# A change to a kernel

A Trainium2 kernel in Tile for eight cores. Each change is traced through the code before it is run; then its result is given, and at the end why.

## The inputs

From the reference program:

~~~python
kernel_name = 'mk_prb_d1_jaxref_r4_046dae'
~~~

The reference program's inputs, by name, type and shape, before any split over the cores:

~~~text
L0_attn_hidden_states: bfloat16 [2, 1024, 1024]
L0_attn_Wqkv: bfloat16 [3072, 1024]
L0_attn_q_ln_w: bfloat16 [1024]
L0_attn_q_ln_b: bfloat16 [1024]
L0_attn_k_ln_w: bfloat16 [1024]
L0_attn_k_ln_b: bfloat16 [1024]
L0_attn_Wout: bfloat16 [1024, 1024]
L0_ffn_weight_real: bfloat16 [1024, 1024]
L0_ffn_bias: bfloat16 [1024]
~~~

## The kernel

This version passes the check below. Lines that stand in the diff are not repeated here, as marked.

~~~python
# ... lines 1 to 5 stand in the diff
AF = mybir.ActivationFunctionType
OP = mybir.AluOpType
AX = mybir.AxisListType
LN_EXP_SET = next(i for i, a in enumerate(act_sets.SETS) if a.name == "natural_log_exp_and_others")
P = 128
S = 1024
D = 1024
NB = 8
NCH = 4
HPC = 8
DT = 8
ISQ = 32.0 ** -0.5
# ... lines 18 to 23 stand in the diff
        "L0_attn_hidden_states": ("core_a", None, None),
        "L0_attn_Wout": (four, None),
        "L0_ffn_weight_real": (four, None),
        "L0_ffn_bias": (four,),
        "L0_attn_q_ln_w": (four,),
        "L0_attn_q_ln_b": (four,),
        "L0_attn_k_ln_w": (four,),
        "L0_attn_k_ln_b": (four,),
    }
def _split3(a):
    bf = ml_dtypes.bfloat16
    a = a.astype(np.float32)
    hi = a.astype(bf)
    r = a - hi.astype(np.float32)
    mid = r.astype(bf)
    lo = (r - mid.astype(np.float32)).astype(bf)
    return np.stack([hi, mid, lo], -1)
def _alibi_table():
    slopes = 2.0 ** (-(np.arange(1, 33, dtype=np.float32) * np.float32(0.25)))
    pos = np.arange(S, dtype=np.float32)
    t = np.zeros((8, P, NB, HPC, 3), ml_dtypes.bfloat16)
    for core in range(8):
        for h in range(HPC):
            t[core, :, :, h, :] = (
                _split3(np.float32(slopes[(core % 4) * HPC + h] / ISQ) * pos).reshape(NB, P, 3).transpose(1, 0, 2)
            )
    return t.reshape(8, P, NB * HPC * 3)
def _spread(tc, out, in_, stream):
    with tc.collective(replica_groups=GROUP8, shared_outs=[out], sems=1, stream=stream) as cc:
# ... lines 53 to 58 stand in the diff
    x = ins["L0_attn_hidden_states"]
    wqkv = ins["L0_attn_Wqkv"]
    pid = nc.sync.partition_id()
    grp = pid % 4
    pid_v = nc.vector.partition_id()
    base_v = (pid_v // 4) * 4
    col_v = (pid_v % 4) * 256
    pid_t = nc.tensor.partition_id()
    base_t = (pid_t // 4) * 4
    table = nc.inline_tensor(_alibi_table(), name="alibi_table")
    tri_d = nc.inline_tensor(
# ... lines 70 to 85 stand in the diff
        wraw = con.tile([P, 10, D], BF, name="wraw")
        xv = x[0].rearrange("(n p) d -> p n d", p=P)
# ... lines 88 to 114 stand in the diff
                in_=ins["L0_attn_" + nm][:].unsqueeze(0).broadcast_to([P, 256]),
            )
        load_x(4, 2)
# ... lines 118 to 126 stand in the diff
        nc.gpsimd.tensor_copy(pad[:, :, 1, :, 32:35], tab[:])
        nc.gpsimd.tensor_scalar(pad[:, :, 0, :, 35:38], tab[:], -1.0, None, OP.mult)
        epsb = con.tile([P, 1], F32, name="epsb")
        nc.vector.memset(epsb[:], EPS)
        nc.scalar.add_instruction(
            mybir.InstLoadActFuncSet(
                name=nc.get_next_instruction_name(), engine=mybir.EngineType.Activation,
                act_func_set_id=LN_EXP_SET, ins=[], outs=[],
            )
        )
        vaug = con.tile([P, NB, HPC, 33], BF, name="vaug")
        nc.gpsimd.memset(vaug[:], 1.0)
        xnT = con.tile([P, DT, S], BF, name="xnT")
# ... lines 140 to 371 stand in the diff
~~~

## The check

Each version is built for the chip and then run in the instruction-level simulator with its race detector on. The run must end, and the outputs must be finite and agree with the reference within bounds. A version can fail by a data race, a semaphore race, a deadlock, NaN or inf, wrong values, a read of memory that it has not written, or a refusal by the build. The simulator fills memory that was never written with NaN and refuses most reads of bytes that still belong to an earlier tile. Tile gives a tile its slot at its first write; tiles of one tag take their slots in the order in which the code first writes them, while other ready work may be reordered; a deadlock over slots is found when the kernel is built.

## Change 1, to the kernel above

~~~diff
--- before.py
+++ after.py
@@ -1,5 +1,6 @@
 import numpy as np
 import ml_dtypes
+from contextlib import ExitStack
 from concourse import act_sets, bass, mybir
 BF = mybir.dt.bfloat16
 F32 = mybir.dt.float32
@@ -18,6 +19,13 @@
 EPS = 1e-5
 MASK = -30000.0
 GROUP8 = [list(range(8))]
+ARRIVE = {
+    "x0": 2.8, "x1": 3.7, "w0": 4.5, "w1": 5.3, "w2": 6.1, "w3": 6.9, "x2": 8.5, "x3": 8.5, "tab": 9.0, "tri": 9.2,
+    "w4": 11.0, "w5": 11.0, "ln": 12.0, "x4": 13.6, "x5": 13.6, "x6": 15.2, "x7": 15.2, "w6": 16.8, "w7": 16.8,
+    "w8": 18.4, "w9": 18.4, "bias": 18.6,
+}
+URGENT = 20.0
+ACT_NORM = [False, False, False, False, True, True, True, True]
 def input_shard_spec():
     four = ("core_b", "hbm")
     return {
@@ -53,6 +61,67 @@
         (recv,) = cc.sems
         inc = cc.remote_dma_broadcast_einops(out, in_, remote_sem=recv, repeat="R p f -> S p R f")
         cc.wait_inc(recv, inc, acquire=[out])
+class Plan:
+    LAT = {"PE": 0.2, "ACT": 0.16, "DVE": 0.15, "POOL": 0.15, "DMA": 0.6, "LOAD": 0.1}
+    def __init__(self, slots):
+        self.ops = []
+        self.slots = slots
+    def add(self, eng, cost, fn=None, deps=(), acq=None, rel=(), bias=0.0):
+        engs = {eng: cost} if isinstance(eng, str) else dict(zip(eng, cost))
+        o = dict(engs=engs, fn=fn, deps=[d for d in deps if d is not None], acq=acq, rel=list(rel), bias=bias,
+                 n=len(self.ops), out=[])
+        for d in o["deps"]:
+            d["out"].append(o)
+        self.ops.append(o)
+        return o
+    def solve(self):
+        order = sorted(self.ops, key=lambda o: -o["n"])
+        for o in order:
+            tail = max((q["rank"] for q in o["out"]), default=0.0)
+            o["rank"] = tail + min(o["engs"].values()) + self.LAT[next(iter(o["engs"]))] + o["bias"]
+        free = {}
+        pool = {k: [0.0] * n for k, n in self.slots.items()}
+        wait = {o["n"]: len(o["deps"]) for o in self.ops}
+        cand = [o for o in self.ops if not o["deps"]]
+        for o in cand:
+            o["ready"] = 0.0
+        result = []
+        while cand:
+            best = None
+            for o in cand:
+                r = o["ready"]
+                if o["acq"]:
+                    if not pool[o["acq"]]:
+                        continue
+                    r = max(r, min(pool[o["acq"]]))
+                for e, cost in o["engs"].items():
+                    t = max(r, free.get(e, 0.0))
+                    key = (round(t, 3), -o["rank"], cost)
+                    if best is None or key < best[0]:
+                        best = (key, o, e, t, cost)
+            assert best, "no op can run"
+            _, o, e, t, cost = best
+            cand.remove(o)
+            o["eng"], o["t"], o["end"] = e, t, t + cost
+            free[e] = t + cost
+            if o["acq"]:
+                p = pool[o["acq"]]
+                p.remove(min(p))
+            for k in o["rel"]:
+                pool[k].append(t + cost + self.LAT[e])
+            result.append(o)
+            for q in o["out"]:
+                wait[q["n"]] -= 1
+                if wait[q["n"]] == 0:
+                    q["ready"] = max(d["end"] + (0.0 if d["eng"] == "PE" and "PE" in q["engs"] else self.LAT[d["eng"]]) for d in q["deps"])
+                    cand.append(q)
+        assert len(result) == len(self.ops)
+        result.sort(key=lambda o: (o["t"], o["n"]))
+        return result
+    def emit(self):
+        for o in self.solve():
+            if o["fn"]:
+                o["fn"](o["eng"])
 def kernel(tc, ins, outs):
     nc = tc.nc
     out = outs[0]
@@ -70,16 +139,15 @@
         np.tile(np.tril(np.full((P, P), MASK, np.float32), -1), (1, 2)).astype(ml_dtypes.bfloat16), name="tri_const"
     )
     ident_d = nc.inline_tensor(np.eye(P, dtype=ml_dtypes.bfloat16), name="ident_const")
-    from contextlib import ExitStack
     with ExitStack() as st:
         con = st.enter_context(tc.sbuf_pool(name="con", bufs=1))
         wk = st.enter_context(tc.sbuf_pool(name="wk", bufs=2))
         w2 = st.enter_context(tc.sbuf_pool(name="w2", bufs=2))
+        w3 = st.enter_context(tc.sbuf_pool(name="w3", bufs=3))
+        w8 = st.enter_context(tc.sbuf_pool(name="w8", bufs=8))
         w4 = st.enter_context(tc.sbuf_pool(name="w4", bufs=4))
-        pp = st.enter_context(tc.sbuf_pool(name="pp", bufs=8))
-        psS = st.enter_context(tc.psum_pool(name="psS", bufs=2))
-        psM = st.enter_context(tc.psum_pool(name="psM", bufs=2))
-        psT = st.enter_context(tc.psum_pool(name="psT", bufs=1))
+        pp = st.enter_context(tc.sbuf_pool(name="pp", bufs=6))
+        psM = st.enter_context(tc.psum_pool(name="psM", bufs=3))
         psO = st.enter_context(tc.psum_pool(name="psO", bufs=1))
         ident = con.tile([P, P], BF, name="ident")
         xs = con.tile([P, NB, D], BF, name="xs")
@@ -88,27 +156,32 @@
         wf = ins["L0_ffn_weight_real"]
         wo = ins["L0_attn_Wout"]
         lnb = con.tile([P, 2, 512], BF, name="lnb")
+        zero = con.tile([P, 512], BF, name="zero")
+        nc.vector.memset(zero[:], 0.0)
         pad = con.tile([P, NB, 2, HPC, 64], BF, name="pad")
         tab = con.tile([P, NB, HPC, 3], BF, name="tab")
         tri = con.tile([P, 2 * P], BF, name="tri")
-        bias = con.tile([1, 256], BF, name="bias")
+        biasb = con.tile([P, 256], BF, name="biasb")
+        part = con.tile([P, NB, 256], F32, name="part")
         def load_x(i, n):
             nc.sync.dma_start(out=xs[:, i:i + n, :], in_=xv[:, i:i + n, :])
-        def load_w(part):
+        def load_w(part, j, n):
             nc.sync.dma_start(
-                out=wraw[:, 2 * part:2 * part + 2, :],
-                in_=wqkv[bass.ds(grp * 256 + part * 1024, 256), :].rearrange("(j p) d -> p j d", p=P),
+                out=wraw[:, 2 * part + j:2 * part + j + n, :],
+                in_=wqkv[bass.ds(grp * 256 + part * 1024 + j * P, n * P), :].rearrange("(j p) d -> p j d", p=P),
             )
         load_x(0, 1)
         nc.sync.dma_start(out=ident[:], in_=ident_d[:, :])
         load_x(1, 1)
-        load_w(0)
-        load_w(1)
+        load_w(0, 0, 1)
+        load_w(0, 1, 1)
+        load_w(1, 0, 1)
+        load_w(1, 1, 1)
         load_x(2, 2)
         nc.sync.dma_start(out=tab[:].rearrange("p a h s -> p (a h s)"),
                           in_=table[bass.ds(pid, 1), :, :].rearrange("o p f -> (o p) f"))
         nc.sync.dma_start(out=tri[:], in_=tri_d[:, :])
-        load_w(2)
+        load_w(2, 0, 2)
         for t, nm in enumerate(("q_ln_w", "k_ln_w", "q_ln_b", "k_ln_b")):
             nc.sync.dma_start(
                 out=lnb[:, t // 2, (t % 2) * 256:(t % 2) * 256 + 256],
@@ -118,9 +191,7 @@
         load_x(6, 2)
         nc.sync.dma_start(out=wraw[:, 6:8, :], in_=wf.rearrange("(j p) d -> p j d", p=P))
         nc.sync.dma_start(out=wraw[:, 8:10, :], in_=wo.rearrange("(j p) d -> p j d", p=P))
-        nc.sync.dma_start(out=bias[:], in_=ins["L0_ffn_bias"][:].unsqueeze(0))
-        ones1 = con.tile([1, P], BF, name="ones1")
-        nc.gpsimd.memset(ones1[:], 1.0)
+        nc.sync.dma_start(out=biasb[:], in_=ins["L0_ffn_bias"][:].unsqueeze(0).broadcast_to([P, 256]))
         nc.gpsimd.memset(pad[:, :, :, :, 32:64].rearrange("p a t h d -> p (a t) h d"), 0.0)
         nc.gpsimd.memset(pad[:, :, 0, :, 32:35], 1.0)
         nc.gpsimd.memset(pad[:, :, 1, :, 35:40], 1.0)
@@ -140,232 +211,350 @@
         wT = con.tile([P, DT, 10 * P], BF, name="wT")
         QT = con.tile([P, 4, S], BF, name="QT")
         KT = con.tile([P, 4, S], BF, name="KT")
-        def evac(eng, dst, src):
-            if eng == "a":
+        T = {}
+        plan = Plan({"te": 4, "pm": 3, "sp": 2, "O": 1, "pt": 6, "xn": 4, "oall": 4, "allf": 3, "junk": 2, "nrm": 4, "osb": 4, "ot": 4, "fin": 4, "dma": 1})
+        add = plan.add
+        def load(n, at):
+            return add("LOAD", 0.0, None, (), None, ()), at
+        arrive = {}
+        def arrival(key, at):
+            o = add("LOAD:" + key, at)
+            plan.LAT["LOAD:" + key] = 0.1
+            arrive[key] = o
+        for k, at in ARRIVE.items():
+            arrival(k, at)
+        EV = ("DVE", "ACT")
+        EVC = (0.62, 0.92)
+        def copy_on(e, dst, src):
+            if e == "ACT":
                 nc.scalar.copy(dst, src)
             else:
                 nc.vector.tensor_copy(dst, src)
-        def weight(part, eng):
-            src = wraw[:, 2 * part:2 * part + 2, :]
-            if part == 3:
-                ws = wk.tile([P, 2, D], BF, name="wsc")
-                asum = wk.tile([P, 2], F32, name="asum")
-                for j in range(2):
-                    nc.scalar.activation(ws[:, j, :], src[:, j, :], AF.Abs, accum_out=asum[:, j:j + 1])
-                al = wk.tile([P, 2], F32, name="al")
-                nc.vector.tensor_scalar(al[:], asum[:], 1.0 / D, None, OP.mult)
-                sg = wk.tile([P, 2, D], BF, name="wsg")
-                nc.scalar.activation(sg[:], src, AF.Sign)
-                ws = wk.tile([P, 2, D], BF, name="wsc")
-                for j in range(2):
-                    nc.vector.tensor_scalar(ws[:, j, :], sg[:, j, :], al[:, j:j + 1], None, OP.mult)
-                src = ws[:]
-            tp = psS.tile([P, DT, 2, P], BF, name="sp")
-            for j in range(2):
+        def flip(key, src, dst, c0, deps, early, rel=()):
+            def pe(_):
+                pool, nm = (T["psE"], "te") if early else (psM, "pm")
+                tp = T["tp", key] = pool.tile([P, DT, P], BF, name=nm)
                 for d in range(DT):
-                    nc.tensor.transpose(tp[:, d, j, :], src[:, j, d * P:(d + 1) * P], ident[:])
-            evac(eng, wT[:, :, part * 256:part * 256 + 256], tp[:].rearrange("p d j c -> p d (j c)"))
-        def rstd_of(var_ap, shape, name):
-            lv = w4.tile(shape, F32, name=name + "l")
-            nc.scalar.activation(lv[:], var_ap, AF.Ln, bias=epsb[:])
-            rs = w4.tile(shape, F32, name=name + "r")
-            nc.scalar.activation(rs[:], lv[:], AF.Exp, scale=-0.5)
-            return rs
-        def xpair(c, eng):
-            tp = psS.tile([P, DT, 2, P], BF, name="sp")
-            for b in range(2):
-                mv = w4.tile([P, 2], F32, name="xmv")
-                bn = w4.tile([P, 2, 6], F32, name="xbn")
-                for h in range(2):
-                    nc.vector.bn_stats(bn[:, h, :], xs[:, 2 * c + b, h * 512:(h + 1) * 512])
-                nc.vector.bn_aggr(mv[:], bn[:].rearrange("p a b -> p (a b)"))
-                rs = rstd_of(mv[:, 1:2], [P, 1], "x")
-                xn = w4.tile([P, D], BF, name="xn")
-                nc.vector.tensor_scalar(xn[:], xs[:, 2 * c + b, :], mv[:, 0:1], rs[:], OP.subtract, OP.mult)
-                for d in range(DT):
-                    nc.tensor.transpose(tp[:, d, b, :], xn[:, d * P:(d + 1) * P], ident[:])
-            evac(eng, xnT[:, :, c * 256:c * 256 + 256], tp[:].rearrange("p d j c -> p d (j c)"))
-        def proj(ps_ap, i, w0, n):
-            for d in range(DT):
-                nc.tensor.matmul(
-                    ps_ap, lhsT=xnT[:, d, i * P:(i + 1) * P], rhs=wT[:, d, w0:w0 + n],
-                    start=(d == 0), stop=(d == DT - 1),
-                )
-        def qk_chunk(c):
-            st_s = w4.tile([P, 24], F32, name="st_s")
-            raws = []
+                    nc.tensor.transpose(tp[:, d, :], src()[:, d * P:(d + 1) * P], ident[:])
+            def ev(e):
+                copy_on(e, dst[:, :, c0:c0 + P], T.pop(("tp", key))[:])
+            slot = "te" if early else "pm"
+            a = add("PE", 0.53, pe, deps, acq=slot, rel=rel)
+            return add(EV, EVC, ev, [a], rel=[slot])
+        def rstd_ops(dep, src, shape, name, scale=1.0):
+            def ln(_):
+                T[name + "l"] = w8.tile(shape, F32, name=name[0] + "l")
+                nc.scalar.activation(T[name + "l"][:], src(), AF.Ln, bias=epsb[:], scale=scale)
+            def ex(_):
+                T[name + "r"] = w8.tile(shape, F32, name=name[0] + "r")
+                nc.scalar.activation(T[name + "r"][:], T[name + "l"][:], AF.Exp, scale=-0.5)
+            a = add("ACT", 0.19, ln, [dep])
+            return add("ACT", 0.1, ex, [a])
+        def norm(i, act):
+            xb = xs[:, i, :]
+            mu = {}
+            if not act:
+                def bn1(h):
+                    def f(_):
+                        if h == 0:
+                            T["xbn", i] = w8.tile([P, 2, 6], F32, name="xbn")
+                        nc.vector.bn_stats(T["xbn", i][:, h, :], xb[:, h * 512:(h + 1) * 512])
+                    return f
+                def ag(_):
+                    T["xmv", i] = w8.tile([P, 2], F32, name="xmv")
+                    nc.vector.bn_aggr(T["xmv", i][:], T["xbn", i][:].rearrange("p a b -> p (a b)"))
+                a = add("DVE", 0.6, bn1(0), [arrive["x%d" % i]])
+                a = add("DVE", 0.6, bn1(1), [a, arrive["x%d" % i]])
+                a = add("DVE", 0.08, ag, [a])
+                r = rstd_ops(a, lambda: T["xmv", i][:, 1:2], [P, 1], "x%d" % i)
+                mean = lambda: T["xmv", i][:, 0:1]
+            else:
+                def s1(_):
+                    T["xsm", i] = w8.tile([P, 4], F32, name="xsm")
+                    T["junk", i] = wk.tile([P, D], BF, name="junk")
+                    nc.scalar.activation(T["junk", i][:], xb, AF.Copy, accum_out=T["xsm", i][:, 0:1])
+                def s2(_):
+                    t = T["xsm", i]
+                    nc.vector.tensor_scalar(t[:, 1:2], t[:, 0:1], 1.0 / D, None, OP.mult)
+                    nc.vector.tensor_scalar(t[:, 2:3], t[:, 0:1], -1.0 / D, None, OP.mult)
+                def s3(_):
+                    t = T["xsm", i]
+                    nc.scalar.activation(T["junk", i][:], xb, AF.Square, bias=t[:, 2:3], accum_out=t[:, 3:4])
+                a = add("ACT", 1.04, s1, [arrive["x%d" % i]], acq="junk")
+                a = add("DVE", 0.14, s2, [a])
+                a = add("ACT", 1.04, s3, [a], rel=["junk"])
+                r = rstd_ops(a, lambda: T["xsm", i][:, 3:4], [P, 1], "x%d" % i, 1.0 / D)
+                mean = lambda: T["xsm", i][:, 1:2]
+            def ap(_):
+                T["xn", i] = w4.tile([P, D], BF, name="xn")
+                nc.vector.tensor_scalar(T["xn", i][:], xb, mean(), T["x%dr" % i][:], OP.subtract, OP.mult)
+            return add("DVE", 0.46, ap, [r], acq="xn")
+        def spread(key, pool, shape, dt, nm, src, stream, slot, cost, deps, rel=()):
+            def f(_):
+                T[key] = pool.tile([P, 8] + shape, dt, name=nm)
+                _spread(tc, T[key][:], src(), stream)
+            a = add("POOL", 0.95, f, deps, acq=slot)
+            return add("DMA", cost, None, [a], rel=rel)
+        xnT_ok = {}
+        for i in range(NB):
+            n = norm(i, ACT_NORM[i])
+            xnT_ok[i] = flip("x%d" % i, lambda i=i: T["xn", i][:], xnT, i * P, [n], i < 4, rel=["xn"])
+        w_ok = {}
+        for j in range(6):
+            w_ok[j] = flip("w%d" % j, lambda j=j: wraw[:, j, :], wT, j * P, [arrive["w%d" % j]], True)
+        asum = con.tile([P, 4], F32, name="asum")
+        for j in (6, 7):
+            def ab(_, j=j):
+                T["fj", j] = wk.tile([P, D], BF, name="junk")
+                nc.scalar.activation(T["fj", j][:], wraw[:, j, :], AF.Abs, accum_out=asum[:, j - 6:j - 5])
+            def al(_, j=j):
+                nc.vector.tensor_scalar(asum[:, j - 4:j - 3], asum[:, j - 6:j - 5], 1.0 / D, None, OP.mult)
+            def sg(_, j=j):
+                nc.scalar.activation(wraw[:, j, :], wraw[:, j, :], AF.Sign)
+            def sc(_, j=j):
+                nc.vector.tensor_scalar(wraw[:, j, :], wraw[:, j, :], asum[:, j - 4:j - 3], None, OP.mult)
+            a = add("ACT", 1.04, ab, [arrive["w%d" % j]], acq="junk", rel=["junk"])
+            b = add("DVE", 0.07, al, [a])
+            c_ = add("ACT", 0.95, sg, [a])
+            d_ = add("DVE", 0.4, sc, [b, c_])
+            w_ok[j] = flip("w%d" % j, lambda j=j: wraw[:, j, :], wT, j * P, [d_], False)
+        for j in (8, 9):
+            w_ok[j] = flip("w%d" % j, lambda j=j: wraw[:, j, :], wT, j * P, [arrive["w%d" % j]], False)
+        def proj(key, i, w0, n, off, deps, first, per):
+            last = None
+            for d0 in range(0, DT, per):
+                def f(_, d0=d0):
+                    if first and d0 == 0:
+                        T[key] = psM.tile([P, 512], F32, name="pm")
+                    for d in range(d0, d0 + per):
+                        nc.tensor.matmul(
+                            T[key][:, off:off + n], lhsT=xnT[:, d, i * P:(i + 1) * P], rhs=wT[:, d, w0:w0 + n],
+                            start=(d == 0), stop=(d == DT - 1),
+                        )
+                last = add("PE", per * n * 0.00052, f, deps if last is None else [last],
+                           acq="pm" if first and d0 == 0 else None)
+            return last
+        def clip(dst, src):
+            nc.vector.tensor_scalar(dst, src, 8.0, -8.0, OP.min, OP.max)
+        kt_ok, qt_ok, v_ok, part_ok = {}, {}, {}, {}
+        def qk(c):
+            bns = []
             for b in range(2):
                 i = 2 * c + b
-                ps = psM.tile([P, 512], F32, name="pm")
-                proj(ps[:], i, 0, 512)
-                raw = w4.tile([P, 512], BF, name="raw")
-                nc.vector.tensor_scalar(raw[:], ps[:], 8.0, -8.0, OP.min, OP.max)
-                for t in range(2):
-                    o = (2 * b + t) * 6
-                    nc.vector.bn_stats(st_s[:, o:o + 6], raw[:, t * 256:(t + 1) * 256])
-                raws.append(raw)
-            st_a = w4.tile([P, 8, 24], F32, name="st_a")
-            _spread(tc, st_a[:], st_s[:], "st")
-            return raws, st_a
-        def qk_finish(c, raws, st_a):
-            mv = wk.tile([P, 4, 2], F32, name="qmv")
-            stc = wk.tile([P, 4, 4, 6], F32, name="stc")
-            nc.vector.tensor_copy(stc[:], st_a[:, bass.ds(base_v, 4), :].rearrange("p r (k s) -> p k r s", s=6))
-            for k in range(4):
-                nc.vector.bn_aggr(mv[:, k, :], stc[:, k].rearrange("p r s -> p (r s)"))
-            rs = rstd_of(mv[:, :, 1:2].rearrange("p a b -> p (a b)"), [P, 4], "q")
+                p = proj(("qk", i), i, 0, 512, 0, [xnT_ok[i]] + [w_ok[j] for j in range(4)], True, 2)
+                def cl(_, i=i):
+                    T["raw", i] = w8.tile([P, 512], BF, name="raw")
+                    clip(T["raw", i][:], T.pop(("qk", i))[:])
+                def bn(_, i=i, b=b):
+                    if b == 0:
+                        T["st_s", c] = w4.tile([P, 24], F32, name="st_s")
+                    for t in range(2):
+                        o = (2 * b + t) * 6
+                        nc.vector.bn_stats(T["st_s", c][:, o:o + 6], T["raw", i][:, t * 256:(t + 1) * 256])
+                a = add("DVE", 0.6, cl, [p], rel=["pm"])
+                bns.append(add("DVE", 0.68, bn, [a] + bns))
+            x_ = spread(("st_a", c), w4, [24], F32, "st_a", lambda: T["st_s", c][:], "st", None, 0.3, bns)
+            def agg(_):
+                mv = T["qmv", c] = w4.tile([P, 4, 2], F32, name="qmv")
+                stc = w4.tile([P, 4, 4, 6], F32, name="stc")
+                nc.vector.tensor_copy(
+                    stc[:], T["st_a", c][:, bass.ds(base_v, 4), :].rearrange("p r (k s) -> p k r s", s=6)
+                )
+                for k in range(4):
+                    nc.vector.bn_aggr(mv[:, k, :], stc[:, k].rearrange("p r s -> p (r s)"))
+            a = add("DVE", 0.65, agg, [x_])
+            r = rstd_ops(a, lambda: T["qmv", c][:, :, 1:2].rearrange("p a b -> p (a b)"), [P, 4], "q%d" % c)
+            done = {0: [], 1: []}
+            for t in (1, 0):
+                for b in range(2):
+                    i = 2 * c + b
+                    def n1(_, t=t, b=b, i=i):
+                        k = 2 * b + t
+                        T["nrm", i, t] = w4.tile([P, 256], BF, name="nrm")
+                        nc.vector.tensor_scalar(
+                            T["nrm", i, t][:], T["raw", i][:, t * 256:(t + 1) * 256],
+                            T["qmv", c][:, k, 0:1], T["q%dr" % c][:, k:k + 1], OP.subtract, OP.mult,
+                        )
+                    def n2(_, t=t, i=i):
+                        nc.vector.tensor_tensor(
+                            T["nrm", i, t][:], T["nrm", i, t][:], lnb[:, 0, t * 256:(t + 1) * 256], OP.mult
+                        )
+                    def n3(_, t=t, i=i):
+                        nc.vector.tensor_tensor(
+                            pad[:, i, t, :, 0:32], T["nrm", i, t][:].rearrange("p (h d) -> p h d", d=32),
+                            lnb[:, 1, t * 256:(t + 1) * 256].rearrange("p (h d) -> p h d", d=32), OP.add,
+                        )
+                    o = add("DVE", 0.26, n1, [r], acq="nrm")
+                    o = add("DVE", 0.2, n2, [o, arrive["ln"]])
+                    done[t].append(add("DVE", 0.2, n3, [o, arrive["tab"]], rel=["nrm"]))
+                dst, ok = (KT, kt_ok) if t else (QT, qt_ok)
+                def tr(_, t=t):
+                    tp = T["hd", c, t] = psM.tile([P, 4, 256], BF, name="pm")
+                    for b in range(2):
+                        for pr in range(4):
+                            nc.tensor.transpose(
+                                tp[:, pr, b * P:(b + 1) * P],
+                                pad[:, 2 * c + b, t, 2 * pr:2 * pr + 2, :].rearrange("p h d -> p (h d)"), ident[:],
+                            )
+                def ev(e, t=t, dst=dst):
+                    copy_on(e, dst[:, :, c * 256:(c + 1) * 256], T.pop(("hd", c, t))[:])
+                o = add("PE", 0.53, tr, done[t], acq="pm")
+                ok[c] = add(EV, EVC, ev, [o], rel=["pm"])
+        def vproj(c):
+            p = None
             for b in range(2):
                 i = 2 * c + b
-                nrm = wk.tile([P, 512], BF, name="nrm")
-                for t in range(2):
-                    k = 2 * b + t
-                    nc.vector.tensor_scalar(
-                        nrm[:, t * 256:(t + 1) * 256], raws[b][:, t * 256:(t + 1) * 256],
-                        mv[:, k, 0:1], rs[:, k:k + 1], OP.subtract, OP.mult,
-                    )
-                nw = wk.tile([P, 512], BF, name="nw")
-                nc.vector.tensor_tensor(nw[:], nrm[:], lnb[:, 0, :], OP.mult)
-                dst = pad[:, i, :, :, 0:32]
+                p = proj(("v", c), i, 512, 256, b * 256, [xnT_ok[i], w_ok[4], w_ok[5]] + ([p] if p else []), b == 0, 4)
+            def cl(_):
+                clip(vaug[:, 2 * c:2 * c + 2, :, 0:32], T.pop(("v", c))[:].rearrange("p (b h d) -> p b h d", b=2, d=32))
+            v_ok[c] = add("DVE", 0.6, cl, [p], rel=["pm"])
+        def ffn(c):
+            p = None
+            pv = part[:, 2 * c:2 * c + 2, :]
+            for b in range(2):
+                i = 2 * c + b
+                p = proj(("f", c), i, 768, 256, b * 256, [xnT_ok[i], w_ok[6], w_ok[7]] + ([p] if p else []), b == 0, 4)
+            def ad(_):
                 nc.vector.tensor_tensor(
-                    dst, nw[:].rearrange("p (t h d) -> p t h d", t=2, d=32),
-                    lnb[:, 1, :].rearrange("p (t h d) -> p t h d", t=2, d=32), OP.add,
+                    pv, xs[:, 2 * c:2 * c + 2, bass.ds(col_v, 256)], biasb[:].unsqueeze(1).broadcast_to([P, 2, 256]),
+                    OP.add,
                 )
-            transposes(c, 1, KT)
-            transposes(c, 0, QT)
-        def transposes(c, t, dst):
-            tp = psT.tile([P, 4, 256], BF, name="tp")
-            for b in range(2):
-                for pr in range(4):
-                    nc.tensor.transpose(
-                        tp[:, pr, b * P:(b + 1) * P],
-                        pad[:, 2 * c + b, t, 2 * pr:2 * pr + 2, :].rearrange("p h d -> p (h d)"),
-                        ident[:],
-                    )
-            nc.vector.tensor_copy(dst[:, :, c * 256:(c + 1) * 256], tp[:])
-        def v_chunk(c):
-            ps = psM.tile([P, 512], F32, name="pm")
-            for b in range(2):
-                proj(ps[:, b * 256:(b + 1) * 256], 2 * c + b, 512, 256)
-            nc.vector.tensor_scalar(
-                vaug[:, 2 * c:2 * c + 2, :, 0:32],
-                ps[:].rearrange("p (b h d) -> p b h d", b=2, d=32), 8.0, -8.0, OP.min, OP.max,
-            )
-        def attention(c):
+            def ev(_):
+                nc.vector.tensor_tensor(pv, T.pop(("f", c))[:].rearrange("p (a b) -> p a b", a=2), pv, OP.add)
+            a = add("DVE", 0.6, ad, [xnT_ok[2 * c], xnT_ok[2 * c + 1], arrive["bias"]])
+            part_ok[c] = add("DVE", 0.6, ev, [p, a], rel=["pm"])
+        steps = [(c, pr, j) for c in range(NCH) for pr in range(4) for j in range(c + 1)]
+        prev = {"S": None, "A": None}
+        oall_ok = {}
+        def switch_pools():
+            if "psS" not in T:
+                early.close()
+                T["psS"] = st.enter_context(tc.psum_pool(name="psS", bufs=2))
+        def step(c, pr, j):
             q0 = c * 256
-            osb = wk.tile([P, 2, HPC, 32], BF, name="osb")
-            for pr in range(4):
-                O = psO.tile([P, 2, 2, 33], F32, name="O")
-                for j in range(c + 1):
-                    diag = j == c
-                    sp = psS.tile([P, 2, 512], F32, name="sp")
-                    pt = pp.tile([P, 2, 512], BF, name="pt")
-                    if diag:
+            diag = j == c
+            g = pr // 2
+            def sc(_):
+                switch_pools()
+                sp = T["sp", c, pr, j] = T["psS"].tile([P, 2, 512], F32, name="sp")
+                if diag:
+                    for h in range(2):
+                        nc.tensor.matmul(
+                            sp[:, h, 0:256], lhsT=ident[:], rhs=tri[:], start=True, stop=False, skip_group_check=True,
+                        )
+                for kk in range(2):
+                    kb = 2 * j + kk
+                    for h in range(2):
+                        r = slice(64 * h, 64 * h + 64)
+                        if not diag:
+                            dst = sp[:, h, kk * 256:kk * 256 + 256]
+                        elif kk == 0:
+                            dst = sp[:, h, :].rearrange("p (t c) -> p t c", t=2)[:, :, 0:P]
+                        else:
+                            dst = sp[:, h, P:2 * P]
+                        lo = P if (diag and kk == 1) else 0
+                        nc.tensor.matmul(
+                            dst, lhsT=KT[r, pr, kb * P:(kb + 1) * P], rhs=QT[r, pr, q0 + lo:q0 + 256],
+                            start=not diag, stop=True, skip_group_check=True,
+                        )
+            def ex(_):
+                pt = T["pt", c, pr, j] = pp.tile([P, 2, 512], BF, name="pt")
+                n = 384 if diag else 512
+                nc.scalar.activation(pt[:, :, 0:n], T.pop(("sp", c, pr, j))[:, :, 0:n], AF.Exp, scale=ISQ)
+            def av(_):
+                if j == 0 and pr % 2 == 0:
+                    T["O", c] = psO.tile([P, 2, 4, 33], F32, name="O")
+                O = T["O", c]
+                pt = T.pop(("pt", c, pr, j))
+                for kk in range(2):
+                    kb = 2 * j + kk
+                    for qb in range(2):
+                        if kb > 2 * c + qb:
+                            continue
+                        off = (P if kk else 256 * qb) if diag else kk * 256 + qb * P
                         for h in range(2):
                             nc.tensor.matmul(
-                                sp[:, h, 0:256], lhsT=ident[:], rhs=tri[:], start=True, stop=False, skip_group_check=True,
+                                O[:, qb, (pr % 2) * 2 + h, :], lhsT=pt[:, h, off:off + P],
+                                rhs=vaug[:, kb, 2 * pr + h, :],
+                                start=(pr % 2 == 0 and kb == 0 and qb == 0 and h == 0), stop=(kb == 2 * c + qb),
+                                skip_group_check=True,
                             )
-                    for kk in range(2):
-                        kb = 2 * j + kk
-                        for h in range(2):
-                            r = slice(64 * h, 64 * h + 64)
-                            if not diag:
-                                dst = sp[:, h, kk * 256:kk * 256 + 256]
-                            elif kk == 0:
-                                dst = sp[:, h, :].rearrange("p (t c) -> p t c", t=2)[:, :, 0:P]
-                            else:
-                                dst = sp[:, h, P:2 * P]
-                            lo = P if (diag and kk == 1) else 0
-                            nc.tensor.matmul(
-                                dst, lhsT=KT[r, pr, kb * P:(kb + 1) * P], rhs=QT[r, pr, q0 + lo:q0 + 256],
-                                start=not diag, stop=True, skip_group_check=True,
-                            )
-                    n = 384 if diag else 512
-                    nc.scalar.activation(pt[:, :, 0:n], sp[:, :, 0:n], AF.Exp, scale=ISQ)
-                    for kk in range(2):
-                        kb = 2 * j + kk
-                        for qb in range(2):
-                            if kb > 2 * c + qb:
-                                continue
-                            off = (P if kk else 256 * qb) if diag else kk * 256 + qb * P
-                            for h in range(2):
-                                nc.tensor.matmul(
-                                    O[:, qb, h, :], lhsT=pt[:, h, off:off + P], rhs=vaug[:, kb, 2 * pr + h, :],
-                                    start=(kb == 0 and qb == 0 and h == 0), stop=(kb == 2 * c + qb),
-                                    skip_group_check=True,
-                                )
-                rc = w4.tile([P, 2, 2, 1], F32, name="rc")
-                nc.vector.reciprocal(rc[:], O[:, :, :, 32:33])
-                nc.vector.tensor_tensor(
-                    osb[:, :, 2 * pr:2 * pr + 2, :], O[:, :, :, 0:32], rc[:].broadcast_to([P, 2, 2, 32]), OP.mult
+            early_users = list(w_ok[j_] for j_ in range(6)) + [xnT_ok[i] for i in range(4)]
+            s_ = add("PE", 0.62 if diag else 0.48, sc,
+                     [prev["S"], kt_ok[c], qt_ok[c], arrive["tri"]] + (early_users if prev["S"] is None else []), acq="sp")
+            e_ = add("ACT", 0.7 if diag else 0.92, ex, [s_], acq="pt", rel=["sp"])
+            a_ = add("PE", 0.2 if diag else 0.27, av, [prev["A"], e_, v_ok[j]],
+                     acq="O" if j == 0 and pr % 2 == 0 else None, rel=["pt"])
+            prev["S"], prev["A"] = s_, a_
+            if diag and pr % 2 == 1:
+                def nr(_):
+                    O = T["O", c]
+                    rc = w4.tile([P, 2, 4, 1], F32, name="rc")
+                    nc.vector.reciprocal(rc[:], O[:, :, :, 32:33])
+                    osb = T["osb", c, g] = w4.tile([P, 2, 4, 32], BF, name="osb")
+                    nc.vector.tensor_tensor(osb[:], O[:, :, :, 0:32], rc[:].broadcast_to([P, 2, 4, 32]), OP.mult)
+                def mt(_):
+                    tp = T["mt", c, g] = psM.tile([P, 2, P], BF, name="pm")
+                    for qb in range(2):
+                        nc.tensor.transpose(
+                            tp[:, qb, :], T["osb", c, g][:, qb].rearrange("p h d -> p (h d)"), ident[:]
+                        )
+                def ev(e):
+                    ot = T["ot", c, g] = w4.tile([P, 256], BF, name="ot")
+                    copy_on(e, ot[:], T.pop(("mt", c, g))[:].rearrange("p a b -> p (a b)"))
+                n_ = add("DVE", 0.6, nr, [a_], acq="osb", rel=["O"])
+                m_ = add("PE", 0.15, mt, [n_], acq="pm", rel=["osb"], bias=URGENT)
+                v_ = add("DVE", 0.2, ev, [m_], acq="ot", rel=["pm"])
+                oall_ok[c, g] = spread(
+                    ("oall", c, g), w4, [256], BF, "oall", lambda: T["ot", c, g][:], "o", "oall", 1.46, [v_], ["ot"]
                 )
-            tp = psT.tile([P, 2, 256], BF, name="tp")
+        def outproj(c):
+            p = None
             for g in range(2):
                 for qb in range(2):
-                    nc.tensor.transpose(
-                        tp[:, g, qb * P:(qb + 1) * P],
-                        osb[:, qb, 4 * g:4 * g + 4, :].rearrange("p h d -> p (h d)"), ident[:],
+                    def f(_, g=g, qb=qb):
+                        if g == 0 and qb == 0:
+                            T["out", c] = psM.tile([P, 512], F32, name="pm")
+                        for r in range(4):
+                            nc.tensor.matmul(
+                                T["out", c][:, qb * 256:(qb + 1) * 256],
+                                lhsT=T["oall", c, g][:, bass.ds(base_t + r, 1), qb * P:(qb + 1) * P]
+                                .rearrange("p o f -> p (o f)"),
+                                rhs=wT[:, 2 * r + g, 1024:1280], start=(g == 0 and qb == 0 and r == 0),
+                                stop=(g == 1 and r == 3), skip_group_check=True,
+                            )
+                    p = add("PE", 0.53, f, [p, oall_ok[c, g], w_ok[8], w_ok[9], oall_ok[c, 0 if c == NCH - 1 else 1]],
+                            acq="pm" if g == 0 and qb == 0 else None, rel=["oall"] if qb == 1 else [])
+            for qb in range(2):
+                def fi(_, qb=qb):
+                    T["fin", c, qb] = w4.tile([P, 256], BF, name="fin")
+                    nc.vector.tensor_tensor(
+                        T["fin", c, qb][:], T["out", c][:, qb * 256:(qb + 1) * 256], part[:, 2 * c + qb, :], OP.add
                     )
-            ot = wk.tile([P, 512], BF, name="ot")
-            nc.vector.tensor_copy(ot[:], tp[:].rearrange("p a b -> p (a b)"))
-            oall = w2.tile([P, 8, 512], BF, name="oall")
-            _spread(tc, oall[:], ot[:], "o")
-            return oall
-        def finish(c, oall):
-            ps = psM.tile([P, 512], F32, name="pm")
-            for qb in range(2):
-                po = ps[:, qb * 256:(qb + 1) * 256]
-                i = 2 * c + qb
-                nc.tensor.matmul(po, lhsT=ones1[:], rhs=bias[:], start=True, stop=False)
-                for d in range(DT):
-                    nc.tensor.matmul(po, lhsT=xnT[:, d, i * P:(i + 1) * P], rhs=wT[:, d, 768:1024], start=False, stop=False)
-                for dt in range(DT):
-                    o = (dt % 2) * 256 + qb * P
-                    nc.tensor.matmul(
-                        po, lhsT=oall[:, bass.ds(base_t + dt // 2, 1), o:o + P].rearrange("p o f -> p (o f)"),
-                        rhs=wT[:, dt, 1024:1280], start=False, stop=(dt == DT - 1),
-                    )
-            fin = wk.tile([P, 512], BF, name="fin")
-            nc.vector.tensor_tensor(
-                fin[:].rearrange("p (a b) -> p a b", a=2), ps[:].rearrange("p (a b) -> p a b", a=2),
-                xs[:, 2 * c:2 * c + 2, bass.ds(col_v, 256)], OP.add
-            )
-            allf = w2.tile([P, 8, 512], BF, name="allf")
-            _spread(tc, allf[:], fin[:], "out")
-            for b in range(2):
-                for qb in range(2):
-                    t0 = c * 256 + qb * P
-                    nc.sync.dma_start(
-                        out=out[b, t0:t0 + P, :].rearrange("p (r e) -> p r e", r=4),
-                        in_=allf[:, 4 * b:4 * b + 4, qb * 256:(qb + 1) * 256],
-                    )
-        pend = [None] * NCH
-        oalls = [None] * NCH
-        xpair(0, "v")
-        weight(0, "a")
-        weight(1, "v")
-        pend[0] = qk_chunk(0)
-        xpair(1, "a")
-        pend[1] = qk_chunk(1)
-        weight(2, "a")
-        v_chunk(0)
-        qk_finish(0, *pend[0])
-        oalls[0] = attention(0)
-        xpair(2, "a")
-        pend[2] = qk_chunk(2)
-        v_chunk(1)
-        qk_finish(1, *pend[1])
-        oalls[1] = attention(1)
-        xpair(3, "v")
-        pend[3] = qk_chunk(3)
-        v_chunk(2)
-        qk_finish(2, *pend[2])
-        oalls[2] = attention(2)
-        weight(3, "v")
-        weight(4, "v")
-        v_chunk(3)
-        qk_finish(3, *pend[3])
-        finish(0, oalls[0])
-        finish(1, oalls[1])
-        oalls[3] = attention(3)
-        finish(2, oalls[2])
-        finish(3, oalls[3])
+                a = add("DVE", 0.33, fi, [p, part_ok[c]], acq="fin", rel=["pm"] if qb == 1 else [])
+                s_ = spread(("allf", c, qb), w3, [256], BF, "allf", lambda qb=qb: T["fin", c, qb][:], "out", "allf", 1.46, [a], ["fin"])
+                def store(_, qb=qb):
+                    for b in range(2):
+                        t0 = c * 256 + qb * P
+                        nc.sync.dma_start(
+                            out=out[b, t0:t0 + P, :].rearrange("p (r e) -> p r e", r=4),
+                            in_=T["allf", c, qb][:, 4 * b:4 * b + 4, :],
+                        )
+                add("DMA", 1.6, store, [s_], rel=["allf"])
+        for c in range(NCH):
+            qk(c)
+            vproj(c)
+        for s_ in steps:
+            step(*s_)
+        for c in range(NCH):
+            ffn(c)
+            outproj(c)
+        early = ExitStack()
+        T["psE"] = early.enter_context(tc.psum_pool(name="psE", bufs=4))
+        with tc.manual_schedule(engines={
+            mybir.EngineType.PE, mybir.EngineType.DVE, mybir.EngineType.Activation, mybir.EngineType.Pool,
+        }):
+            wps = psM.tile([P, 512], F32, name="pm")
+            for _ in range(11):
+                nc.tensor.matmul(wps[:], lhsT=zero[:, 0:P], rhs=zero[:], start=True, stop=True)
+            plan.emit()
~~~

### Trace

1. Hunks in order.
 - Imports, `ARRIVE`, `ACT_NORM` and class `Plan`: a build-time list scheduler with slot counts per tag.
 - Pools: `w3`, `w8`; `pp` 8 to 6; `psM` 2 to 3; `psS` and `psT` leave the head; `psE` with 4 buffers is opened late.
 - Constants `zero`, `biasb`, `part`; `load_w(part, j, n)`; `ones1` and `bias` leave.
 - Body: each former function becomes plan entries. `O` is `[P,2,4,33]`, `oall` and `allf` are 256 wide, FFN goes to `part`, and emission runs under `manual_schedule`.

2. PSUM space. `pm` takes `[P,512]` F32, `[P,4,256]` BF, `[P,DT,P]` BF and `[P,2,P]` BF, each at most 2 KiB, so 3 banks. `O` is 264·4 = 1056 bytes, 1 bank. `te` is 2 KiB, 4 banks. The total is 8. After `early.close()`, `psS` has 2 × 4 KiB = 4 banks, again 8. The Trainium skill gives 8 banks per partition: it fits exactly.

3. Can a `te` tile be opened or read after the switch? Its users are x flips with `i < 4` and w flips 0 to 5. The first score carries `early_users`, which lists exactly those ten evacuations, so its time exceeds all of theirs. `switch_pools()` runs inside that first `sc`. The later x 4 to 7 and w 6 to 9 use `pm`. `psS` tiles then take banks whose readers were all emitted, and Tile orders reuse.

4. Is emission a legal order? `solve` gives each op t no earlier than every dependency's end, and a slot is taken only at or after its release time. Sorting by `(o["t"], o["n"])` keeps producers before consumers and releases before acquisitions. Duplicate dependencies, such as `oall_ok[c, 1]` twice for g=1, append to `out` twice and count twice, so the counter still reaches 0 once.

5. Modelled slots against pools: te 4/4, pm 3/3, sp 2/2, O 1/1, pt 6/6, xn, oall, nrm, osb, ot and fin 4/4, allf 3/3, junk 2/2. Unmodelled tags: `raw`, `xr`, `xl` have 8 uses in `w8` with 8 buffers; `xbn`, `xmv`, `xsm` have 4 uses in 8; `st_s`, `st_a`, `qmv`, `stc` have 4 uses in 4; `rc` is written and read within one DVE closure. `wps` takes a `pm` slot first, but has only 11 matmuls on PE ahead of everything else, so its release waits on nothing later.

6. Can holders of `pm` starve the plan? v(2) or ffn(2) may hold a slot while awaiting `xnT_ok[5]`, whose flip also needs `pm`. Three such holders at once would trip `assert best`. Two are tied to chunk 2, and a third would need x6 flipped before x5, though ACT takes norms 4 to 7 by falling rank. Likewise out(c) holds `pm` until `part_ok[c]`; ffn is ready once w6 and w7 are flipped, well before most `oall` data. No such trip follows from the numbers, but the complete greedy timetable is too long to form here, which leaves some risk.

7. Accumulation in `O`. `start=(pr % 2 == 0 and kb == 0 and qb == 0 and h == 0)` is one start per tile. The Trainium skill says `first_mm` clears the written-bits of the bank and a later matmul overwrites where a bit is clear. Columns for qb=1, h=1 and the odd pr start clear, overwrite, then add on later kb. The chain `prev["A"]` keeps that start first. For c=0 there are two tiles, pr 0–1 and 2–3; `nr` releases `O` before pr=2 rebinds `T["O", c]`. For c=3, j runs 0 to 3 with kb up to 7 for qb=1 and 6 for qb=0, by the `continue`.

8. Output projection: the only start is g=0, qb=0, r=0; qb=1 finds clear bits, and g=1 adds to both. `fi` depends on the last p. The operand `oall[:, base_t + r]` with `wT[:, 2 * r + g, 1024:1280]` matches feature r·256 + g·128 + p, since osb's (h d) is 4·32 = 128. Two groups of v and ffn in one bank run one after the other: the second half depends on the first, so its start clears only bits of a finished half.

9. Scores: tri writes columns 0:256 with a start; kk=0 adds to 0:128 and overwrites 256:384; kk=1 adds to 128:256; `ex` reads 384. All bytes read are written.

10. Norm on ACT: the sum goes to column 0, mean and −mean to 1 and 2, `Square` with bias −mean accumulates into column 3, then Ln with scale 1/D plus eps and Exp of −0.5 give rstd. All statistics are F32. Columns are written before being read.

11. FFN weights: `asum` columns j−6 hold sums, j−4 means: 0,1 and 2,3. `sg` follows `ab` on ACT, and `sc` depends on both `al` and `sg`. In-place operands coincide exactly. The result is the former sign times mean.

12. `part` is xs + biasb, then FFN is added by `ev`, then `fi` adds projection. All three terms of the removed PSUM chain survive. Each DVE op has at most one PSUM input, and `col_v` and `base_v` are used on DVE, `base_t` on PE. GpSimd touches no PSUM.

13. Q and K: `lnb[:, 0, t*256:…]` is weight and row 1 bias, as the load loop places them; t=1 goes to `KT`. `T["nrm", i, t]` is consumed by n2 and n3 in order. Loop closures bind `t`, `b`, `i`, `d0`, `j`, `qb` as defaults, so late binding does not bite.

14. Spreads: "o" and "out" now have 8 each. All cores build the same plan, so Pool issues them in one order. The store reads `allf[:, 4b:4b+4, :]` as `[P,4,256]`, matching r=4, e=256. Lines of `_spread` are printed, but the semaphore handling of `tc.collective` is not; no changed line bypasses `wait_inc(... acquire=[out])`.

15. SBUF: constants are about 121 KiB; `w4` about 37, `w8` about 10, `w3` 12, `pp` 12, `wk` 4, near 196 of about 208 KiB. This is beyond the 5 KiB margin.

16. Weighing: no certain fault appears. The riskiest access is the first `sp` write into former `te` banks, closed by `early_users`. The remaining doubt is the plan's `pm` starvation and collectives under manual order. The forecast is a pass.

Verdict before the run: it passes the check (chance of passing: 72 in 100).

### Result

The version passed the check.

## Why change 1 passed

A near version deadlocked:

~~~text
concourse.bass_interp.DeadlockException: Deadlock detected!
Tile junk_490 (needed by I-491, InstActivation from kernel.py::308) is waiting for a slot of tag 'junk' (without tag= or offset=, a tile's tag is its name) of pool 'wk' (bufs=2); all of that tag's slots are held by junk_393, junk_474.
Tile pm_527 (needed by I-528, InstMatmult from kernel.py::394) is waiting for a slot of tag 'pm' (without tag= or offset=, a tile's tag is its name) of pool 'psM' (bufs=3); all of that tag's slots are held by pm_420, pm_432, pm_493.
If the tiles on a line above must be live at the same time, raise bufs= for their tag or give some of them another tag.
[cut]
~~~

From that version to this one (the hunks that bear on the fault; 7 others are left out):

~~~diff
--- before.py
+++ after.py
@@ -212,5 +213,5 @@
         KT = con.tile([P, 4, S], BF, name="KT")
         T = {}
-        plan = Plan({"te": 4, "pm": 3, "sp": 2, "O": 1, "pt": 6, "xn": 4, "oall": 4, "allf": 3})
+        plan = Plan({"te": 4, "pm": 3, "sp": 2, "O": 1, "pt": 6, "xn": 4, "oall": 4, "allf": 3, "junk": 2, "nrm": 4, "osb": 4, "ot": 4, "fin": 4, "dma": 1})
         add = plan.add
         def load(n, at):
@@ -270,5 +271,5 @@
             else:
                 def s1(_):
-                    T["xsm", i] = w4.tile([P, 4], F32, name="xsm")
+                    T["xsm", i] = w8.tile([P, 4], F32, name="xsm")
                     T["junk", i] = wk.tile([P, D], BF, name="junk")
                     nc.scalar.activation(T["junk", i][:], xb, AF.Copy, accum_out=T["xsm", i][:, 0:1])
@@ -280,7 +281,7 @@
                     t = T["xsm", i]
                     nc.scalar.activation(T["junk", i][:], xb, AF.Square, bias=t[:, 2:3], accum_out=t[:, 3:4])
-                a = add("ACT", 1.04, s1, [arrive["x%d" % i]])
+                a = add("ACT", 1.04, s1, [arrive["x%d" % i]], acq="junk")
                 a = add("DVE", 0.14, s2, [a])
-                a = add("ACT", 1.04, s3, [a])
+                a = add("ACT", 1.04, s3, [a], rel=["junk"])
                 r = rstd_ops(a, lambda: T["xsm", i][:, 3:4], [P, 1], "x%d" % i, 1.0 / D)
                 mean = lambda: T["xsm", i][:, 1:2]
@@ -313,5 +314,5 @@
             def sc(_, j=j):
                 nc.vector.tensor_scalar(wraw[:, j, :], wraw[:, j, :], asum[:, j - 4:j - 3], None, OP.mult)
-            a = add("ACT", 1.04, ab, [arrive["w%d" % j]])
+            a = add("ACT", 1.04, ab, [arrive["w%d" % j]], acq="junk", rel=["junk"])
             b = add("DVE", 0.07, al, [a])
             c_ = add("ACT", 0.95, sg, [a])
~~~

The place most likely to break is slot order under `manual_schedule`: instructions keep the order that `plan.emit()` gives, so a tile first written before its tag's previous holder is finished with can leave an engine waiting on work queued behind it.

The near version shows this. An `InstActivation` needs a third `junk` while both buffers of `wk` are held, and its plan dictionary had no "junk" key, so the solver could emit three `s1` or `ab` ops before an `s3`. ACT then stops at that op, and the `s3` that would free a slot likely sits behind it. The `pm` wait on the next line names a matmul; it is likely a knock-on of the stalled ACT.

Here `"junk": 2` matches `bufs=2`; `s1` has `acq="junk"`, `s3` has `rel=["junk"]`, and `ab` takes and returns one. `solve` skips an op when `if not pool[o["acq"]]` holds, so a third `junk` is emitted only after a release.

`nrm`, `osb`, `ot` and `fin` get the same treatment, and `xbn`, `xmv`, `xsm` and the rstd tiles move to `w8`. What each of those prevents alone, and `URGENT`, is not run separately. The rule comes from the code and the message.

On a chip. No chip run of this version is shown, and a pass in the simulator leaves that open.

The trace in hindsight. Steps 4 and 5 decided it: releases precede acquisitions, and the modelled counts equal the pools. Step 5's counts hold: x and q statistics use separate names; it only omits `ql` and `qr`, 4 uses each in 8 buffers, which is harmless. Step 15's figures hold as well: the printed `con` tiles sum to about 121 KiB and the `w4` tiles to about 37. The space did fit, since the build passed. Step 6's doubt over `pm` is settled for this timetable. Step 14 rested on `_spread`, whose wait line is printed.

To carry over. When engines run in a manually planned order, check that every tag whose uses exceed its bufs is counted in the plan, with its release on the last op that reads or writes the tile, and that no count exceeds the pool's bufs. A tag written and last read inside one closure on one engine, as `rc` is, needs no count.
